# Natural token order for the x1 scratch, routed-row ids and output, and a reworked final stage with the pair sum on the tensor engine

A Trainium2 kernel in raw Bass, reviewed for correctness before it was run.

## The reference

~~~python
import numpy as np
import jax
import jax.numpy as jnp
def _softmax(x, axis=-1):
    return jax.nn.softmax(x, axis=axis)
def _gelu(x):
    return jax.nn.gelu(x, approximate=True)
def _silu(x):
    return jax.nn.silu(x)
def _sigmoid(x):
    return jax.nn.sigmoid(x)
def _layernorm(x, axis=-1, eps=1e-05):
    m = jnp.mean(x, axis=axis, keepdims=True)
    v = jnp.var(x, axis=axis, keepdims=True)
    return (x - m) / jnp.sqrt(v + eps)
def _scatter_add(tgt, idx, src, axis=0):
    return tgt.at[idx].add(src)
def _segment_sum(src, seg, n):
    return jax.ops.segment_sum(src, seg, n)
kernel_name = 'mk_seq_postln_d1_jaxref_r8_88af9b'
def setup_inputs(seed: int=0):
    np.random.seed(seed)
    _w = jnp.asarray
    def _L0_attn_setup():
        import jax, jax.numpy as jnp
        import numpy as np
        N_HEADS = 16
        MODEL_DIM = 128
        INPUT_DIM = 128
        HEAD_DIM = MODEL_DIM // N_HEADS
        key = jax.random.key(seed)
        k_x, k_wq, k_bq, k_wo, k_bo = jax.random.split(key, 5)
        B, S = (2, 256)
        x = jax.random.normal(k_x, (B, S, INPUT_DIM), dtype=jnp.float32)
        lim1 = 1.0 / np.sqrt(INPUT_DIM)
        w_qkv = jax.random.uniform(k_wq, (INPUT_DIM, 3 * MODEL_DIM), minval=-lim1, maxval=lim1, dtype=jnp.float32)
        b_qkv = jax.random.uniform(k_bq, (3 * MODEL_DIM,), minval=-lim1, maxval=lim1, dtype=jnp.float32)
        lim2 = 1.0 / np.sqrt(MODEL_DIM)
        w_out = jax.random.uniform(k_wo, (MODEL_DIM, MODEL_DIM), minval=-lim2, maxval=lim2, dtype=jnp.float32)
        b_out = jax.random.uniform(k_bo, (MODEL_DIM,), minval=-lim2, maxval=lim2, dtype=jnp.float32)
        return {'x': x, 'w_qkv': w_qkv, 'b_qkv': b_qkv, 'w_out': w_out, 'b_out': b_out}
    _L0_attn_in = _L0_attn_setup()
    def _L0_ffn_setup():
        import jax, jax.numpy as jnp
        import numpy as np
        D_MODEL, FF_DIM = (128, 256)
        N_SHARED, N_ROUTED, TOP_K = (1, 8, 2)
        BATCH, SEQ = (2, 256)
        key = jax.random.key(seed)
        ks = jax.random.split(key, 8)
        init = lambda k, shape: jax.random.normal(k, shape, jnp.float32) * 0.02
        x = jax.random.normal(ks[0], (BATCH, SEQ, D_MODEL), jnp.float32)
        Wg = init(ks[1], (D_MODEL, N_ROUTED))
        Ws1 = init(ks[2], (D_MODEL, FF_DIM))
        Ws3 = init(ks[3], (D_MODEL, FF_DIM))
        Ws2 = init(ks[4], (FF_DIM, D_MODEL))
        We1 = init(ks[5], (N_ROUTED, D_MODEL, FF_DIM))
        We3 = init(ks[6], (N_ROUTED, D_MODEL, FF_DIM))
        We2 = init(ks[7], (N_ROUTED, FF_DIM, D_MODEL))
        return {'x': x, 'Wg': Wg, 'Ws1': Ws1, 'Ws3': Ws3, 'Ws2': Ws2, 'We1': We1, 'We3': We3, 'We2': We2}
    _L0_ffn_in = _L0_ffn_setup()
    _d = {'L0_attn_x': _L0_attn_in['x'], 'L0_attn_w_qkv': _L0_attn_in['w_qkv'], 'L0_attn_b_qkv': _L0_attn_in['b_qkv'], 'L0_attn_w_out': _L0_attn_in['w_out'], 'L0_attn_b_out': _L0_attn_in['b_out'], 'L0_ffn_Wg': _L0_ffn_in['Wg'], 'L0_ffn_Ws1': _L0_ffn_in['Ws1'], 'L0_ffn_Ws3': _L0_ffn_in['Ws3'], 'L0_ffn_Ws2': _L0_ffn_in['Ws2'], 'L0_ffn_We1': _L0_ffn_in['We1'], 'L0_ffn_We3': _L0_ffn_in['We3'], 'L0_ffn_We2': _L0_ffn_in['We2']}
    _x0 = _d['L0_attn_x']
    _d['L0_attn_x'] = jax.random.normal(jax.random.fold_in(jax.random.key(seed), 1), (8, 512, 128), dtype=_x0.dtype)
    del _x0
    return _d
def reference(L0_attn_x, L0_attn_w_qkv, L0_attn_b_qkv, L0_attn_w_out, L0_attn_b_out, L0_ffn_Wg, L0_ffn_Ws1, L0_ffn_Ws3, L0_ffn_Ws2, L0_ffn_We1, L0_ffn_We3, L0_ffn_We2):
    def _L0_attn_ref(x, w_qkv, b_qkv, w_out, b_out):
        import jax, jax.numpy as jnp
        import numpy as np
        N_HEADS = 16
        MODEL_DIM = 128
        INPUT_DIM = 128
        HEAD_DIM = MODEL_DIM // N_HEADS
        B, S, _ = x.shape
        qkv = x @ w_qkv + b_qkv
        qkv = qkv.reshape(B, N_HEADS, S, 3 * HEAD_DIM)
        q, k, v = jnp.split(qkv, 3, axis=-1)
        scale = 1.0 / np.sqrt(HEAD_DIM).astype(np.float32)
        scores = jnp.einsum('bhqd,bhkd->bhqk', q, k) * scale
        attn = jax.nn.softmax(scores, axis=-1)
        vals = jnp.einsum('bhqk,bhkd->bhqd', attn, v)
        vals = vals.transpose(0, 2, 1, 3).reshape(B, S, N_HEADS * HEAD_DIM)
        return vals @ w_out + b_out
    def _L0_ffn_ref(x, Wg, Ws1, Ws3, Ws2, We1, We3, We2):
        import jax, jax.numpy as jnp
        import numpy as np
        D_MODEL, FF_DIM = (128, 256)
        N_SHARED, N_ROUTED, TOP_K = (1, 8, 2)
        BATCH, SEQ = (2, 256)
        B, S, d = x.shape
        E = Wg.shape[1]
        xf = x.reshape(-1, d)
        T = xf.shape[0]
        gates = jax.nn.sigmoid(xf @ Wg)
        vals, idx = jax.lax.top_k(gates, TOP_K)
        vals = vals / vals.sum(axis=-1, keepdims=True)
        w = jnp.zeros((T, E), x.dtype).at[jnp.arange(T)[:, None], idx].add(vals)
        shared = jax.nn.silu(xf @ Ws1) * (xf @ Ws3) @ Ws2
        h = jax.nn.silu(jnp.einsum('td,edf->tef', xf, We1)) * jnp.einsum('td,edf->tef', xf, We3)
        routed = jnp.einsum('tef,efd,te->td', h, We2, w)
        out = (shared + routed) / (N_SHARED + TOP_K)
        return out.reshape(B, S, d)
    x = L0_attn_x
    x = _layernorm(x + _L0_attn_ref(x, L0_attn_w_qkv, L0_attn_b_qkv, L0_attn_w_out, L0_attn_b_out), axis=-1)
    x = _layernorm(x + _L0_ffn_ref(x, L0_ffn_Wg, L0_ffn_Ws1, L0_ffn_Ws3, L0_ffn_Ws2, L0_ffn_We1, L0_ffn_We3, L0_ffn_We2), axis=-1)
    return x
_drawn_inputs = setup_inputs
def setup_inputs(seed=0):
    import zlib
    import numpy as np
    out = dict(_drawn_inputs(seed))
    spreads = {}
    factors = {'L0_attn_w_qkv': 3.569,
     'L0_attn_b_qkv': 6.055,
     'L0_attn_w_out': 3.353,
     'L0_ffn_Wg': 8.0,
     'L0_ffn_Ws1': 8.0,
     'L0_ffn_Ws3': 8.0,
     'L0_ffn_Ws2': 8.0,
     'L0_ffn_We1': 8.0,
     'L0_ffn_We3': 8.0,
     'L0_ffn_We2': 8.0}
    for name, (base, spread) in spreads.items():
        noise = np.random.default_rng([zlib.crc32(name.encode()), seed]).standard_normal(out[name].shape)
        drawn = base * np.exp(spread * noise) if base else spread * noise
        out[name] = jnp.asarray(drawn.astype(out[name].dtype))
    for name, factor in factors.items():
        out[name] = (out[name] * factor).astype(out[name].dtype)
    return out
~~~

## The kernel before

This version passed the check below.

Parts that the change does not touch are left out, as marked.

~~~python
from contextlib import ExitStack
import concourse.bass as bass
from concourse import mybir
F32 = mybir.dt.float32
F32R = mybir.dt.float32r
BF16 = mybir.dt.bfloat16
I32 = mybir.dt.int32
ALU = mybir.AluOpType
ACT = mybir.ActivationFunctionType
AX = mybir.AxisListType
P = 128
EPS = 1e-5
TOP_K = 2
class Jobs:
    def __init__(self, batches):
        self.quads = 4 * batches
        self.batches = batches
        self.index = {}
        n = 0
        for s in range(-4, self.quads + 4):
            for at in range(8):
                for kind in self.at(s // 4, s % 4, at):
# ... lines 23 to 53 left out
def layer(nc, x, w_qkv, b_qkv, w_out, b_out, wg, ws1, ws3, ws2, we1, we3, we2, out):
    B, S, D = x.shape
    E, _, F = we1.shape
    NC = 16
    HD = D // NC
    NCH = S // P
    QUADS = B * S // P
    TILES = QUADS
    SCALE = 1.0 / float(HD) ** 0.5
    KR = 9 * HD
    PR = 3 * HD
    K_ROWS = [(0, 0, 3), (PR, 1, 3), (PR + 2 * HD, 0, 1), (2 * PR, 2, 3), (2 * PR + HD, 0, 2)]
    STACK_DMAS = 3 + len(K_ROWS)
    KM = KR + 2
    NE = E + 1
    SLOTS = TILES * TOP_K + E
    ROW = D + 2
    NFC = F // P
    jobs = Jobs(B)
    SETUP_STEPS = 4
    CLEARS = 7
    ALONE = (mybir.EngineType.Pool, mybir.EngineType.SP)
    ctx = ExitStack()
    with ctx:
        def sb(name, shape, dt=F32):
            return ctx.enter_context(nc.sbuf_tensor(name, shape, dt))
        def psum(name, shape):
            return ctx.enter_context(nc.psum_tensor(name, shape, F32))
        def sem(name):
            return ctx.enter_context(nc.semaphore(name))
        parts_dram = nc.dram_tensor("parts_dram", (2, 2, 4, 3, P, 32), BF16).ap()
        x1_dram = nc.dram_tensor("x1_dram", (TILES * P, D), F32).ap()
        slots_dram = nc.dram_tensor("slots_dram", (SLOTS * P, ROW), F32).ap()
        y2_dram = nc.dram_tensor("y2_dram", (1 + TILES * P * TOP_K, D), F32).ap()
# ... lines 88 to 194 left out
        rden_done = sem("rden_done")
        xr_loaded = sem("xr_loaded")
        xres_done = sem("xres_done")
        stats_done = sem("stats_done")
        mv_done = sem("mv_done")
        veps_done = sem("veps_done")
        rstd_done = sem("rstd_done")
        x1_done = sem("x1_done")
        x1_stored = sem("x1_stored")
        rows_done = sem("rows_done")
        const_done = sem("const_done")
        route_step = sem("route_step")
        ids_done = sem("ids_done")
        scattered = sem("scattered")
        CLEARED = 16 * (SLOTS // 8)
        CONSTS = 8
        high_done = sem("high_done")
        low_done = sem("low_done")
        SPLIT_AT = QUADS - 2
        ROUTE_STEPS = 44
        CHOSEN = 14
        PLACED = 38
        def need(eng, s, value):
            if isinstance(value, int) and value <= 0:
                return
            eng.wait_ge(s, value)
            if not isinstance(value, int) and eng.engine in ALONE:
                eng.sem_inc(passed, 1)
        def has(b, i, ahead):
            return not isinstance(b, int) or 0 <= 4 * b + i + ahead < QUADS
        def finishing(b):
            return not isinstance(b, int) or 1 <= b <= B
        def routing(b):
            return not isinstance(b, int) or 2 <= b <= B
        def run_stages(eng, stage):
            for s in range(-4, 8):
                stage(s // 4, s % 4)
# ... lines 232 to 236 left out
        def choose(dve, b, at):
# ... lines 238 to 242 left out
            if at == 0:
                dve.tensor_scalar(tmp[:], ge[:], 1.0, None, ALU.add).then_inc(route_step, 1)
                done(1)
                dve.reciprocal(g[:], tmp[:]).then_inc(route_step, 1)
# ... lines 247 to 257 left out
            elif at == 3:
                done(6)
                dve.tensor_tensor(hot[:, 0], experts, per_tile(pick[:]), ALU.is_equal).then_inc(route_step, 1)
                done(7)
                dve.scalar_tensor_tensor(g2[:], hot[:, 0], -2.0, g[:], ALU.mult, ALU.add).then_inc(route_step, 1)
            elif at == 4:
                done(8)
# ... lines 265 to 273 left out
            elif at == 6:
                done(12)
                dve.tensor_tensor(hot[:, 1], experts, per_tile(pick[:]), ALU.is_equal).then_inc(route_step, 1)
                done(13)
                dve.tensor_tensor(both[:], hot[:, 0], hot[:, 1], ALU.add).then_inc(route_step, 1)
            else:
                dve.tensor_tensor(tot[:], top[:, 0, :], top[:, 1, :], ALU.add).then_inc(route_step, 1)
                done(15)
                dve.reciprocal(tot[:], tot[:]).then_inc(route_step, 1)
                done(16)
                need(dve, scattered, CLEARED + 16 * NCH * TOP_K * b)
                dve.scalar_tensor_tensor(rows[:, :, :, D + 1].rearrange("p t j -> p j t"), top[:],
                                         1.0 / (1 + TOP_K), tot[:, None, :].broadcast_to([P, TOP_K, NCH]),
                                         ALU.mult, ALU.mult).then_inc(route_step, 1)
        def read_counts(dve, b, bank, read):
            dve.wait_ge(route_step, ROUTE_STEPS * b + 17)
# ... lines 290 to 299 left out
        def place(dve, b, at):
# ... lines 301 to 306 left out
            if at == 0:
# ... lines 308 to 311 left out
                dve.tensor_tensor(fits[:], per_expert(room[:]), limits[:, None, :].broadcast_to([P, E, NCH]),
                                  ALU.add).then_inc(route_step, 1)
                done(19)
                dve.tensor_tensor(held2[:], held[:], cum[:, :, NCH - 1], ALU.add).then_inc(route_step, 1)
                done(21)
                dve.tensor_tensor(fits[:], per_expert(held2[:]), fits[:], ALU.is_gt).then_inc(route_step, 1)
                done(22)
                dve.tensor_reduce(more[:], fits[:], AX.X, ALU.add).then_inc(route_step, 1)
                dve.tensor_tensor(cum[:], cum[:], count[:], ALU.subtract).then_inc(route_step, 1)
            elif at == 1:
# ... lines 322 to 324 left out
                done(24)
                dve.tensor_tensor(cum[:], cum[:], per_expert(held[:]), ALU.add).then_inc(route_step, 1)
                done(25)
                dve.tensor_scalar(ends[:], ends[:], end[:, 0:1], None, ALU.add).then_inc(route_step, 1)
                done(26)
                dve.tensor_tensor(pos[:], before[:], cum[:].rearrange("p e t -> p t e"), ALU.add) \
                   .then_inc(route_step, 1)
            elif at == 2:
# ... lines 333 to 339 left out
                done(30)
                dve.tensor_tensor(pos[:], pos[:], by_tile(shift[:]), ALU.add).then_inc(route_step, 1)
                done(31)
                dve.tensor_tensor(shift2[:], shift2[:], shift[:], ALU.subtract).then_inc(route_step, 1)
            elif at == 3:
                done(33)
                dve.tensor_tensor(tmp[:], tmp[:], by_tile(shift2[:]), ALU.mult).then_inc(route_step, 1)
                done(34)
                dve.tensor_tensor(pos[:], pos[:], tmp[:], ALU.add).then_inc(route_step, 1)
                done(35)
                dve.tensor_tensor(sel[:], hot[:], pos[:, None].broadcast_to([P, TOP_K, NCH, E]), ALU.mult) \
                   .then_inc(route_step, 1)
                done(36)
                dve.tensor_reduce(slot[:], sel[:], AX.X, ALU.add).then_inc(route_step, 1)
                done(37)
                dve.tensor_copy(slot_i[:], slot[:]).then_inc(route_step, 1)
            else:
                dve.scalar_tensor_tensor(shift2[:], more[:], 0.0, shift2[:], ALU.is_gt, ALU.mult) \
                   .then_inc(route_step, 1)
                done(39)
                dve.tensor_tensor(shift[:], shift[:], shift2[:], ALU.add).then_inc(route_step, 1)
                dve.scalar_tensor_tensor(room[:], more[:], float(P), room[:], ALU.mult, ALU.add) \
                   .then_inc(route_step, 1)
                dve.tensor_copy(held[:], held2[:]).then_inc(route_step, 1)
                dve.tensor_copy(end[:], ends[:, E - 1:E]).then_inc(route_step, 1)
                dve.tensor_copy(all_ends[:, bass.ds(b, 1), :], ends[:, None, :]).then_inc(route_step, 1)
                done(ROUTE_STEPS)
        def copy_rows(pool, b):
            need(pool, x1_done, b + 1)
            need(pool, scattered, CLEARED + 16 * NCH * TOP_K * b)
            for j in range(TOP_K):
                pool.tensor_copy(rows[:, :, j, 0:D], x1[:]).then_inc(rows_done, 1)
            need(pool, ids_done, b + 1)
            pool.tensor_copy(rows[:, :, :, D], ids[:]).then_inc(rows_done, 1)
            need(pool, rows_done, 3 * (b + 1))
            pool.tensor_scalar(ids[:], ids[:], float(NCH * P * TOP_K), None, ALU.add).then_inc(ids_done, 1)
        def scatter_rows(pool, b, tiles):
            need(pool, route_step, ROUTE_STEPS * b + PLACED)
            for t in tiles:
                for j in range(TOP_K):
                    pool.indirect_dma_start(slots_dram, bass.IndirectOffsetOnAxis(ap=slot_i[:, j, t:t + 1], axis=0),
                                            rows[:, t, j, :], None).then_inc(scattered, 16)
        def count_rows(pe, bank):
            both_flat = both[:].rearrange("p t e -> p (t e)")
            pe.matmul(bank[:, 0:NCH * E], lower[:], both_flat, start=True, stop=True)
            return pe.matmul(bank[:, NCH * E:2 * NCH * E], ones[:], both_flat, start=True, stop=True)
        def pe_job(pe, kind, b, i):
# ... lines 387 to 428 left out
            elif kind == "gate":
                for c in range(NCH):
                    ins = pe.matmul(shared[:, c * E:(c + 1) * E], x1T[:, c * P:(c + 1) * P], w_g[:],
                                    start=True, stop=True)
            ins.then_inc(job_ready, 1)
        def act_job(act, kind, b, i):
            q = 4 * b + i
# ... lines 436 to 454 left out
            elif kind == "gate":
                need(act, route_step, ROUTE_STEPS * (b - 2) + 1)
                act.activation(ge[:].rearrange("p t e -> p (t e)"), shared[:, 0:NCH * E], ACT.Exp,
                               scale=-1.0).then_inc(job_read, 1)
        def dve_job(dve, kind, b, i):
            q = 4 * b + i
# ... lines 461 to 472 left out
            elif kind == "mT":
                need(dve, m_loaded, 32 * (q + 1))
                dve.tensor_scalar(m2[:, 0, :], shared[0:16, 0:P], -1.0, None, ALU.mult).then_inc(msplit_step, 1)
                need(dve, msplit_step, q + 2)
                dve.scalar_tensor_tensor(m2[:, 1, :], shared[0:16, 0:P], -1.0, m2[:, 0, :], ALU.mult,
                                         ALU.subtract).then_inc(job_read, 1)
            elif kind == "proj":
                dve.wait_ge(xres_done, b)
                need(dve, x1_done, b - 1)
                dve.tensor_tensor(res[:], shared[:].rearrange("p (q d) -> p q d", d=D), xres[:], ALU.add) \
                   .then_inc(job_read, 1)
        def statistics(dve, b, at):
            if at == 1:
                dve.wait_ge(job_read, jobs.number("proj", b, 2) + 1)
            if at in (1, 3):
                for c in range(at - 1, at + 1):
                    dve.bn_stats(stats[:, c, :], res[:, c, :]).then_inc(stats_done, 1)
            if at == 5:
                dve.wait_ge(stats_done, NCH * b)
                dve.sem_inc(passed, 1)
                for c in range(NCH):
                    dve.bn_aggr(mv[:, c, :], stats[:, c, :]).then_inc(mv_done, 1)
        def normalize(dve, b, at):
            if at == 1:
                dve.wait_ge(rstd_done, b)
                need(dve, x1_stored, 16 * (b - 1))
                need(dve, rows_done, 3 * (b - 1))
            if at in (1, 3):
                for c in range(at - 1, at + 1):
                    ins = dve.tensor_scalar(x1[:, c, :], res[:, c, :], mv[:, c, 0:1], rstd[:, c:c + 1],
                                            ALU.subtract, ALU.mult)
                if at == 3:
                    ins.then_inc(x1_done, 1)
        def deviation(pool, b):
            need(pool, mv_done, NCH * b)
            pool.tensor_scalar(veps[:], mv[:, :, 1], EPS, None, ALU.add).then_inc(veps_done, 1)
            need(pool, veps_done, b)
            pool.tensor_tensor(rstd[:], veps[:], half[:], ALU.pow).then_inc(rstd_done, 1)
        def store_x1(sp, b):
            need(sp, x1_done, b)
            sp.dma_start(x1_dram[bass.ds((b - 1) * 4 * P, 4 * P), :].rearrange("(q p) d -> p q d", p=P),
                         x1[:]).then_inc(x1_stored, 16)
        x_rows = x.rearrange("b s d -> (b s) d")
        x_perm = x.rearrange("b (t q l) d -> b l t q d", q=NCH, l=4)
        out_perm = out.rearrange("b (t q l) d -> b l t q d", q=NCH, l=4)
        def repeated(ap, n):
            return bass.AP(tensor=ap.tensor, offset=ap.offset, ap=[[0, n]] + [list(d) for d in ap.ap])
        NBUF = 8
        even = prob[:, 0].rearrange("p h c t -> p (h c t)")
        xsum = even[:, 0:TILES * D].rearrange("p (t d) -> p t d", d=D)
        eb = even[:, TILES * D:TILES * D + NBUF * ROW].rearrange("p (n d) -> p n d", d=ROW)
        block_loaded = [sem(f"block_loaded{n}") for n in range(NBUF)]
        part = ExitStack()
        attention = part.enter_context(nc.Block())
        @attention.sync
        def _(sp):
            sp.dma_start(w_raw[:], w_qkv.rearrange("i (c k d) -> i c k d", k=3, d=HD)).then_inc(qkv_loaded, 16)
            def load_x(b, i):
                if has(b, i, 2):
                    bb, ii = (b, i - 2) if i > 1 else (b - 1, i + 2)
                    need(sp, job_ready, jobs.number("xT", bb, ii) + 1)
                sp.dma_start(xin[:, i % 2, :], x_rows[bass.ds((4 * b + i + 4) * P, P), :]).then_inc(x_loaded[i % 2], 16)
            load_x(-1, 0)
            load_x(-1, 1)
# ... lines 537 to 541 left out
            for low in range(4):
                sp.dma_start(bv[32 * low:32 * low + 32], repeated(bias_low[low, 2], 32)).then_inc(w_loaded, 16)
            sp.dma_start(w_o[:], w_out).then_inc(w_loaded, 16)
            sp.dma_start(b_o[:], b_out.partition_broadcast(P)).then_inc(w_loaded, 16)
# ... lines 546 to 558 left out
            def stage(b, i):
# ... lines 560 to 578 left out
                    for row, i0, i1 in K_ROWS:
                        sp.dma_start(ks[row:row + HD * (i1 - i0), st],
                                     parts_dram[par, 1, :, i0:i1].rearrange("h i (d c) t -> (i d) h (c t)", d=HD)) \
                          .then_inc(stack_loaded[par], 16)
                if finishing(b) and i == 0:
                    if not isinstance(b, int) or b > 1:
                        need(sp, job_read, jobs.number("proj", b - 1, 2) + 1)
                    for low in range(4):
                        sp.dma_start(xres[32 * low:32 * low + 32], x_perm[b - 1, low]).then_inc(xr_loaded, 16)
                if finishing(b) and i == 3:
                    store_x1(sp, b)
                if isinstance(b, int) and 0 <= q < 8:
                    load_expert_weights(q)
            run_stages(sp, stage)
            need(sp, pv_done, QUADS - 1)
            need(sp, x1_stored, 16 * (B - 1))
            for r in range(NBUF):
                sp.dma_start(eb[:, r, 0:D], x1_dram[r * P:(r + 1) * P, :]).then_inc(block_loaded[r], 16)
        @attention.gpsimd
        def _(pool):
            pool.memset(ident[:], 0.0).then_inc(setup, 1)
            pool.wait_ge(setup, 1)
            pool.affine_select(out=ident[:], in_=ident[:], compare_op=ALU.not_equal, fill=1.0, base=0,
                               pattern=[[-1, P]], channel_multiplier=1).then_inc(setup, 1)
            pool.wait_ge(qkv_loaded, 16)
            pool.tensor_copy(wq[:].rearrange("p (d c) -> p c d", d=HD), w_raw[:, :, 0, :]).then_inc(setup, 1)
            pool.tensor_copy(wv[:], w_raw[:, :, 2, :]).then_inc(setup, 1)
            pool.wait_ge(cleared, CLEARS)
            pool.memset(v[:, :, :, :, HD:HD + 1], 1.0).then_inc(blank_done, 1)
            pool.memset(blank[:, :, D:D + 1], float(2 * TOP_K * TILES * P)).then_inc(blank_done, 1)
            def clear_slots(n):
                pool.wait_ge(blank_done, 2)
                pool.dma_start(slots_dram[n * 8 * P:(n + 1) * 8 * P, :].rearrange("(p r) d -> p r d", p=P),
                               blank[:]).then_inc(scattered, 16)
            def stage(b, i):
# ... lines 614 to 629 left out
                if has(b, i, 1):
# ... lines 631 to 633 left out
                    pool.tensor_tensor(v[:, (i + 1) % 2, :, :, 0:HD], v_raw[:],
                                       bv[:, None].broadcast_to([P, 4, NCH, HD]), ALU.add).then_inc(v_ready, 1)
                if routing(b) and i == 0:
                    copy_rows(pool, b - 2)
                if routing(b) and i >= 2 and not (isinstance(b, int) and b == B):
                    scatter_rows(pool, b - 2, range(2 * i - 4, 2 * i - 2))
                if finishing(b) and i == 0:
                    need(pool, xr_loaded, 64 * b)
                    pool.tensor_tensor(xres[:], xres[:], b_o[:, None, :].broadcast_to([P, NCH, D]), ALU.add) \
                        .then_inc(xres_done, 1)
                if isinstance(b, int) and -1 <= q < SLOTS // 8 - 1:
                    clear_slots(q + 1)
                if isinstance(b, int) and q == 0:
                    routing_constants()
                if isinstance(b, int) and b == 1 and i == 3:
                    pool.wait_ge(scattered, CLEARED)
            def routing_constants():
                pool.iota(iota_i[:], pattern=[[1, E]], base=0, channel_multiplier=0).then_inc(const_done, 1)
                pool.memset(ones[:], 1.0).then_inc(const_done, 1)
                pool.memset(after_tile0[:], 1.0).then_inc(const_done, 1)
                pool.iota(ids_i[:], pattern=[[TOP_K * P, NCH], [1, TOP_K]], base=1, channel_multiplier=TOP_K) \
                    .then_inc(const_done, 1)
                pool.wait_ge(const_done, 4)
                pool.affine_select(out=lower[:], in_=ones[:], compare_op=ALU.is_gt, fill=0.0, base=0,
                                   pattern=[[1, P]], channel_multiplier=-1).then_inc(const_done, 1)
                pool.tensor_copy(iota_e[:], iota_i[:]).then_inc(const_done, 1)
                pool.tensor_scalar(limits[:], iota_i[:, 0:NCH], float(P), None, ALU.mult).then_inc(const_done, 1)
                pool.memset(after_tile0[:, :, 0:1], 0.0).then_inc(const_done, 1)
                pool.tensor_copy(ids[:], ids_i[:]).then_inc(ids_done, 1)
            run_stages(pool, stage)
        @attention.scalar
        def _(act):
            act.wait_ge(qkv_loaded, 16)
            act.activation(wk[:].rearrange("p (d c) -> p c d", d=HD), w_raw[:, :, 1, :], ACT.Copy).then_inc(wk_done, 1)
            act.wait_ge(bias_loaded, 32)
            def stage(b, i):
                q = 4 * b + i
                if has(b, i, -2):
# ... lines 672 to 676 left out
                for j in range(4):
                    for u in range(2):
                        for c in range(2):
                            if has(b, i, 0):
# ... lines 681 to 683 left out
                                act.activation(prob[:, i % 2, j, 2 * u + c, :], scoreB[:, c], ACT.Exp,
                                               scale=SCALE).then_inc(exp_done, 1)
                        for kind in jobs.at(b, i, 2 * j + u):
                            if kind not in ("valsT", "proj", "mT", "counts"):
# ... lines 688 to 698 left out
        def _(dve):
# ... lines 700 to 705 left out
            def stage(b, i):
                q = 4 * b + i
                for at in range(8):
# ... lines 709 to 715 left out
                    if i == 0 and at % 2 and routing(b):
                        if at == 1:
                            dve.wait_ge(job_read, jobs.number("gate", b - 1, 3) + 1)
                            dve.wait_ge(const_done, CONSTS)
                        choose(dve, b - 2, at - 1)
                        choose(dve, b - 2, at)
# ... lines 722 to 735 left out
            dve.memset(ks[64:96, 1], 1.0).then_inc(ones_set, 1)
            dve.memset(half[:], -0.5).then_inc(cleared, 1)
            for state in (held, room, shift, end):
                dve.memset(state[:], 0.0).then_inc(cleared, 1)
# ... lines 740 to 745 left out
        def _(pe):
            pe.wait_ge(setup, 2)
            def stage(b, i):
# ... lines 749 to 751 left out
                def score_a(at, c):
                    if has(b, i, 2):
# ... lines 754 to 758 left out
                        if c == 1:
                            ins.then_inc(a_ready, 1)
                def score_b(at, c):
                    if has(b, i, 0):
# ... lines 763 to 768 left out
                for at in range(8):
# ... lines 770 to 776 left out
                    if u == 1 and has(b, i, -1):
# ... lines 778 to 784 left out
                        if j == 3:
                            ins.then_inc(pv_done, 1)
            run_stages(pe, stage)
        part.close()
        late = prob[:, 1].rearrange("p h c t -> p (h c t)")
        used = [0]
        def lb(shape, dt=F32):
            n = 1
            for d in shape:
# ... lines 794 to 815 left out
        BESIDE = {0: ("counts", "valsT"), 1: ("oT",), 2: ("proj",), 7: ("x1T",), 8: ("gate",)}
        STAGE_OF = {"counts": 1, "valsT": 1, "oT": 1, "proj": 2, "x1T": 3, "gate": 3}
        NB = TILES + SLOTS
        G = NB // NBUF
        G_SHARED = TILES // NBUF
# ... lines 821 to 837 left out
        y_stored = [sem(f"y_stored{n}") for n in range(NBUF)]
        def run_blocks(eng, block):
            def group(k):
                for r in range(NBUF):
# ... lines 842 to 855 left out
        def _(pool):
            pool.iota(block_no_i[:], pattern=[[0, 1]], base=0, channel_multiplier=1).then_inc(late_const, 1)
            pool.memset(turn[:], 1.0).then_inc(late_const, 1)
            pool.wait_ge(late_const, 2)
# ... lines 860 to 865 left out
            def block(k, r):
# ... lines 867 to 870 left out
                need(pool, y_stored[r], 16 * (k - G_SHARED))
                pool.tensor_copy(yrow_i[:, r:r + 1], eb[:, r, D:D + 1]).then_inc(yrow_done, 1)
                need(pool, yrow_done, n - TILES + 1)
                need(pool, y_done, n + 1)
                pool.indirect_dma_start(y2_dram, bass.IndirectOffsetOnAxis(ap=yrow_i[:, r:r + 1], axis=0),
                                        yo[:, r, :], None, bounds_check=TOP_K * TILES * P, oob_is_err=False) \
                    .then_inc(y_stored[r], 16)
            run_blocks(pool, block)
        @moe.sync
        def _(sp):
            def block(k, r):
                n = NBUF * k + r
                if not exists(k, r) or isinstance(k, int) and k == 0:
                    return
                if isinstance(k, int) and n == TILES - 5:
                    store_x1(sp, B)
                if isinstance(k, int) and n == TILES - 4:
                    sp.wait_ge(x1_stored, 16 * B)
                if exists(k, r, NBUF):
                    need(sp, ebT_ready, n - NBUF + 1)
                    need(sp, y_done, n - NBUF + 1)
                    if is_routed(k, r, NBUF):
                        need(sp, yrow_done, n - TILES - NBUF + 1)
                if not is_routed(k, r):
                    sp.dma_start(eb[:, r, 0:D], x1_dram[bass.ds(n * P, P), :]).then_inc(block_loaded[r], 16)
                else:
                    if isinstance(k, int) and n == TILES:
                        need(sp, scattered, CLEARED + 16 * TILES * TOP_K)
                    sp.dma_start(eb[:, r, :], slots_dram[bass.ds((n - TILES) * P, P), :]) \
                      .then_inc(block_loaded[r], 16)
            run_blocks(sp, block)
        @moe.vector
        def _(dve):
            def beside(n):
                if n == 0:
                    read_counts_job(dve, B)
                    dve_job(dve, "valsT", B, 1)
                elif n in (1, 2):
                    place(dve, B - 2, n - 1)
                elif n == 3:
# ... lines 911 to 933 left out
                elif n == 23:
                    dve.wait_ge(late_const, 4)
                    dve.scalar_tensor_tensor(passed_ends[:], all_ends[:], block_no[:, 0:1], turn[:], ALU.is_le,
                                             ALU.mult).then_inc(owner_done, 1)
                    dve.wait_ge(owner_done, 1)
                    dve.tensor_reduce(owner[:], passed_ends[:].rearrange("p b e -> p (b e)"), AX.X, ALU.add) \
# ... lines 940 to 950 left out
            def block(k, r):
# ... lines 952 to 961 left out
                if exists(k, r, 2) and not is_routed(k, r, 2):
                    dve.wait_ge(y_ready, n - 1)
                    dve.scalar_tensor_tensor(xsum[:, bass.ds(n - 2, 1), :], scoreB[:, r % 2, 0:D][:, None, :],
                                             1.0 / (1 + TOP_K), eb[:, (r - 2) % NBUF, None, 0:D],
                                             ALU.mult, ALU.add).then_inc(y_done, 1)
                if exists(k, r, -2):
                    ebT_lows(r + 2, n + 2)
# ... lines 969 to 972 left out
        def _(act):
            def ebT_highs(r, n):
                act.wait_ge(ebT_ready, n + 1)
                need(act, h_ready, n - 1)
                act.activation(ebT_high[:, r % 2, :], scoreA[:, 1, r % 2, 0:P], ACT.Copy).then_inc(ebT_high_done, 1)
            ebT_highs(0, 0)
            ebT_highs(1, 1)
            def block(k, r):
                n = NBUF * k + r
                if exists(k, r):
                    act.wait_ge(h_ready, n + 1)
                    need(act, gated_done, n - 1)
                    act.activation(silu[:, r % 2, :], scoreA[:, 0, r % 2, 0:F], ACT.Silu).then_inc(silu_done, 1)
                if exists(k, r, 2) and is_routed(k, r, 2):
                    c = (r - 2) % NBUF
# ... lines 988 to 990 left out
                    if isinstance(k, int) and n - 2 == TILES:
                        act.wait_ge(y_done, TILES)
                    act.activation(yo[:, c, :], scoreB[:, r % 2, 0:D], ACT.Copy,
                                   scale=eb[:, c, D + 1:D + 2]).then_inc(y_done, 1)
                if exists(k, r, -2):
                    ebT_highs(r + 2, n + 2)
# ... lines 997 to 1002 left out
        def _(pe):
# ... lines 1004 to 1011 left out
            def turn_block(k, r, n):
                pe.wait_ge(block_loaded[r % NBUF], 16 * (k + r // NBUF + 1))
                pe.transpose(scoreA[:, 1, r % 2, 0:P], eb[:, r % NBUF, 0:D], ident[:]).then_inc(ebT_ready, 1)
            def beside(n):
                for kind in BESIDE.get(n, ()):
# ... lines 1017 to 1021 left out
                if n == 24:
                    pe.wait_ge(counts_read, 1)
                    pe.wait_ge(owner_done, 2)
                    pe.transpose(late_owner, owner[:, 0:1], ident[:]).then_inc(owner_ready, 1)
                if n == TILES - 2:
                    pe.wait_ge(routed, 1)
# ... lines 1028 to 1032 left out
            def block(k, r):
# ... lines 1034 to 1043 left out
                if exists(k, r, 1):
                    pe.wait_ge(gated_done, n)
                    need(pe, gT_copied, n - 1)
                    for c in range(NFC):
                        ins = pe.transpose(pvp[:, c * P:(c + 1) * P], gated[:, (r - 1) % 2, c * P:(c + 1) * P],
                                           ident[:])
                    ins.then_inc(gT_ready, 1)
                if exists(k, r, 2):
                    e = expert(k, r, 2)
# ... lines 1053 to 1055 left out
                        pe.wait_ge(y_done, n - 3)
                    y = scoreB[:, r % 2, 0:D]
                    for c in range(NFC):
                        ins = pe.matmul(y, gatedT[:, r % 2, c * P:(c + 1) * P],
                                        w2_flat[:, bass.ds(e * NFC * D + c * D, D)],
                                        start=(c == 0), stop=(c == NFC - 1))
                    ins.then_inc(y_ready, 1)
                if exists(k, r, -2):
                    turn_block(k, r + 2, n + 2)
                if isinstance(k, int):
                    beside(n)
            run_blocks(pe, block)
        used[0] = 0
        ROOM = 4
        yb = lb([ROOM, 4, TOP_K, D])
        z = lb([ROOM, 4, D])
        fst = lb([ROOM, 4, 6])
        fmv = lb([ROOM, 4, 2])
        fve = lb([ROOM, 4])
        fneg = lb([ROOM, 4])
        frs = lb([ROOM, 4])
        fmr = lb([ROOM, 4])
        yb_loaded = [sem(f"yb_loaded{r}") for r in range(ROOM)]
        pair_done = sem("pair_done")
        z_done = sem("z_done")
        fstats_done = sem("fstats_done")
        fmv_done = sem("fmv_done")
        fve_done = sem("fve_done")
        frs_done = sem("frs_done")
        fmr_done = sem("fmr_done")
        norm_done = sem("norm_done")
        out_stored = [sem(f"out_stored{r}") for r in range(ROOM)]
        pool_stored = [sem(f"pool_stored{r}") for r in range(ROOM)]
        part.close()
        part = ExitStack()
        final = part.enter_context(nc.Block())
        y2_rows = y2_dram[1:1 + TOP_K * TILES * P, :].rearrange("(t p j) d -> p t (j d)", p=P, j=TOP_K)
        def store_rows(eng, n, low, stored):
            eng.dma_start(out_perm[n, low], z[32 * low:32 * low + 32, n % ROOM]).then_inc(stored[n % ROOM], 16)
        @final.sync
        def _(sp):
            for r in range(NBUF):
                need(sp, y_stored[r], 16 * (G - G_SHARED))
            def load(n):
                sp.dma_start(yb[:, n % ROOM].rearrange("p t j d -> p t (j d)"),
                             y2_rows[:, 4 * n:4 * n + 4, :]).then_inc(yb_loaded[n % ROOM], 16)
            for n in range(ROOM):
                load(n)
            for n in range(B):
                if n + ROOM < B:
                    need(sp, pair_done, n + 1)
                    load(n + ROOM)
                need(sp, norm_done, n + 1)
                for low in range(3):
                    store_rows(sp, n, low, out_stored)
            for r in range(ROOM):
                need(sp, out_stored[r], 48 * (B // ROOM))
                need(sp, pool_stored[r], 16 * (B // ROOM))
        @final.gpsimd
        def _(pool):
            for n in range(B + 1):
                r = n % ROOM
                if n < B:
                    need(pool, fmv_done, 4 * n + 4)
                    need(pool, norm_done, n - ROOM + 1)
                    pool.tensor_scalar(fve[:, r], fmv[:, r, :, 1], EPS, None, ALU.add).then_inc(fve_done, 1)
                    pool.tensor_scalar(fneg[:, r], fmv[:, r, :, 0], -1.0, None, ALU.mult).then_inc(fve_done, 1)
                    need(pool, fve_done, 2 * (n + 1))
                    pool.tensor_tensor(frs[:, r], fve[:, r], half[:], ALU.pow).then_inc(frs_done, 1)
                    need(pool, frs_done, n + 1)
                    pool.tensor_tensor(fmr[:, r], fneg[:, r], frs[:, r], ALU.mult).then_inc(fmr_done, 1)
                if n > 0:
                    need(pool, norm_done, n)
                    store_rows(pool, n - 1, 3, pool_stored)
        @final.scalar
        def _(act):
            for n in range(B):
                act.wait_ge(fmr_done, n + 1)
                r = n % ROOM
                for c in range(4):
                    ins = act.activation(z[:, r, c, :], z[:, r, c, :], ACT.Identity, scale=frs[:, r, c:c + 1],
                                         bias=fmr[:, r, c:c + 1])
                ins.then_inc(norm_done, 1)
        @final.vector
        def _(dve):
            for n in range(B):
                r = n % ROOM
                need(dve, yb_loaded[r], 16 * (n // ROOM + 1))
                need(dve, out_stored[r], 48 * (n // ROOM))
                need(dve, pool_stored[r], 16 * (n // ROOM))
                dve.tensor_tensor(z[:, r], yb[:, r, :, 0, :], yb[:, r, :, 1, :], ALU.add).then_inc(pair_done, 1)
                need(dve, pair_done, n + 1)
                dve.tensor_tensor(z[:, r], z[:, r], xsum[:, n * 4:n * 4 + 4, :], ALU.add).then_inc(z_done, 1)
                need(dve, z_done, n + 1)
                for c in range(4):
                    dve.bn_stats(fst[:, r, c, :], z[:, r, c, :]).then_inc(fstats_done, 1)
                dve.wait_ge(fstats_done, 4 * n + 4)
                need(dve, fmr_done, n - ROOM + 1)
                for c in range(4):
                    dve.bn_aggr(fmv[:, r, c, :], fst[:, r, c, :]).then_inc(fmv_done, 1)
        part.close()
_INS = ["L0_attn_x", "L0_attn_w_qkv", "L0_attn_b_qkv", "L0_attn_w_out", "L0_attn_b_out", "L0_ffn_Wg", "L0_ffn_Ws1",
        "L0_ffn_Ws3", "L0_ffn_Ws2", "L0_ffn_We1", "L0_ffn_We3", "L0_ffn_We2"]
def kernel(**inputs):
    import numpy as np
    import concourse.bacc as bacc
    from concourse.bass_utils import run_bass_kernel_spmd
    nc = bacc.Bacc("TRN2", target_bir_lowering=False, num_devices=1)
    arrays, args = {}, []
    for name in _INS:
        a = np.ascontiguousarray(inputs[name])
        arrays[f"in_{name}"] = a
        args.append(nc.dram_tensor(f"in_{name}", a.shape, mybir.dt.from_np(a.dtype), kind="ExternalInput").ap())
    out = nc.dram_tensor("out", inputs["L0_attn_x"].shape, F32, kind="ExternalOutput").ap()
# ... lines 1170 to 1173 left out
~~~

## The change

The change stores normalized attention rows to `x1_dram` in natural token order and gives each routed row an id in that order. The final stage can then load `y2_dram` and store `out` with long contiguous runs per partition. The final pair sum moves from the vector engine to PSUM accumulation through an identity matmul, except for the first batch. Six `z` buffers and delayed stores let the adds, statistics, normalization and DMAs of neighbouring batches overlap.

~~~diff
--- before.py
+++ after.py
@@ -206,9 +206,9 @@
         route_step = sem("route_step")
         ids_done = sem("ids_done")
         scattered = sem("scattered")
         CLEARED = 16 * (SLOTS // 8)
-        CONSTS = 8
+        CONSTS = 11
         high_done = sem("high_done")
         low_done = sem("low_done")
         SPLIT_AT = QUADS - 2
         ROUTE_STEPS = 44
@@ -494,9 +494,9 @@
                     dve.bn_aggr(mv[:, c, :], stats[:, c, :]).then_inc(mv_done, 1)
         def normalize(dve, b, at):
             if at == 1:
                 dve.wait_ge(rstd_done, b)
-                need(dve, x1_stored, 16 * (b - 1))
+                need(dve, x1_stored, 64 * (b - 1))
                 need(dve, rows_done, 3 * (b - 1))
             if at in (1, 3):
                 for c in range(at - 1, at + 1):
                     ins = dve.tensor_scalar(x1[:, c, :], res[:, c, :], mv[:, c, 0:1], rstd[:, c:c + 1],
@@ -509,13 +509,14 @@
             need(pool, veps_done, b)
             pool.tensor_tensor(rstd[:], veps[:], half[:], ALU.pow).then_inc(rstd_done, 1)
         def store_x1(sp, b):
             need(sp, x1_done, b)
-            sp.dma_start(x1_dram[bass.ds((b - 1) * 4 * P, 4 * P), :].rearrange("(q p) d -> p q d", p=P),
-                         x1[:]).then_inc(x1_stored, 16)
+            for low in range(4):
+                sp.dma_start(x1_perm[b - 1, low], x1[32 * low:32 * low + 32]).then_inc(x1_stored, 16)
         x_rows = x.rearrange("b s d -> (b s) d")
         x_perm = x.rearrange("b (t q l) d -> b l t q d", q=NCH, l=4)
-        out_perm = out.rearrange("b (t q l) d -> b l t q d", q=NCH, l=4)
+        x1_perm = x1_dram.rearrange("(b t q l) d -> b l t q d", t=32, q=NCH, l=4)
+        x1_blocks = x1_dram.rearrange("(b p c) d -> b c p d", p=P, c=NCH)
         def repeated(ap, n):
             return bass.AP(tensor=ap.tensor, offset=ap.offset, ap=[[0, n]] + [list(d) for d in ap.ap])
         NBUF = 8
         even = prob[:, 0].rearrange("p h c t -> p (h c t)")
@@ -590,11 +591,11 @@
                 if isinstance(b, int) and 0 <= q < 8:
                     load_expert_weights(q)
             run_stages(sp, stage)
             need(sp, pv_done, QUADS - 1)
-            need(sp, x1_stored, 16 * (B - 1))
+            need(sp, x1_stored, 64 * (B - 1))
             for r in range(NBUF):
-                sp.dma_start(eb[:, r, 0:D], x1_dram[r * P:(r + 1) * P, :]).then_inc(block_loaded[r], 16)
+                sp.dma_start(eb[:, r, 0:D], x1_blocks[r // NCH, r % NCH]).then_inc(block_loaded[r], 16)
         @attention.gpsimd
         def _(pool):
             pool.memset(ident[:], 0.0).then_inc(setup, 1)
             pool.wait_ge(setup, 1)
@@ -650,11 +651,13 @@
             def routing_constants():
                 pool.iota(iota_i[:], pattern=[[1, E]], base=0, channel_multiplier=0).then_inc(const_done, 1)
                 pool.memset(ones[:], 1.0).then_inc(const_done, 1)
                 pool.memset(after_tile0[:], 1.0).then_inc(const_done, 1)
-                pool.iota(ids_i[:], pattern=[[TOP_K * P, NCH], [1, TOP_K]], base=1, channel_multiplier=TOP_K) \
-                    .then_inc(const_done, 1)
-                pool.wait_ge(const_done, 4)
+                for low in range(4):
+                    pool.wait_ge(const_done, 3 + low)
+                    pool.iota(ids_i[32 * low:32 * low + 32], pattern=[[TOP_K * 4, NCH], [1, TOP_K]],
+                              base=1 + TOP_K * low, channel_multiplier=TOP_K * NC).then_inc(const_done, 1)
+                pool.wait_ge(const_done, 7)
                 pool.affine_select(out=lower[:], in_=ones[:], compare_op=ALU.is_gt, fill=0.0, base=0,
                                    pattern=[[1, P]], channel_multiplier=-1).then_inc(const_done, 1)
                 pool.tensor_copy(iota_e[:], iota_i[:]).then_inc(const_done, 1)
                 pool.tensor_scalar(limits[:], iota_i[:, 0:NCH], float(P), None, ALU.mult).then_inc(const_done, 1)
@@ -884,16 +887,16 @@
                     return
                 if isinstance(k, int) and n == TILES - 5:
                     store_x1(sp, B)
                 if isinstance(k, int) and n == TILES - 4:
-                    sp.wait_ge(x1_stored, 16 * B)
+                    sp.wait_ge(x1_stored, 64 * B)
                 if exists(k, r, NBUF):
                     need(sp, ebT_ready, n - NBUF + 1)
                     need(sp, y_done, n - NBUF + 1)
                     if is_routed(k, r, NBUF):
                         need(sp, yrow_done, n - TILES - NBUF + 1)
                 if not is_routed(k, r):
-                    sp.dma_start(eb[:, r, 0:D], x1_dram[bass.ds(n * P, P), :]).then_inc(block_loaded[r], 16)
+                    sp.dma_start(eb[:, r, 0:D], x1_blocks[n // NCH, n % NCH]).then_inc(block_loaded[r], 16)
                 else:
                     if isinstance(k, int) and n == TILES:
                         need(sp, scattered, CLEARED + 16 * TILES * TOP_K)
                     sp.dma_start(eb[:, r, :], slots_dram[bass.ds((n - TILES) * P, P), :]) \
@@ -1067,89 +1070,115 @@
             run_blocks(pe, block)
         used[0] = 0
         ROOM = 4
         yb = lb([ROOM, 4, TOP_K, D])
-        z = lb([ROOM, 4, D])
+        Z_ROOM = 6
+        z = lb([Z_ROOM, 4, D])
+        AHEAD = 2
+        BY_DVE = 1
         fst = lb([ROOM, 4, 6])
         fmv = lb([ROOM, 4, 2])
         fve = lb([ROOM, 4])
         fneg = lb([ROOM, 4])
         frs = lb([ROOM, 4])
         fmr = lb([ROOM, 4])
         yb_loaded = [sem(f"yb_loaded{r}") for r in range(ROOM)]
         pair_done = sem("pair_done")
+        dve_pair_done = sem("dve_pair_done")
         z_done = sem("z_done")
         fstats_done = sem("fstats_done")
         fmv_done = sem("fmv_done")
         fve_done = sem("fve_done")
         frs_done = sem("frs_done")
         fmr_done = sem("fmr_done")
         norm_done = sem("norm_done")
-        out_stored = [sem(f"out_stored{r}") for r in range(ROOM)]
-        pool_stored = [sem(f"pool_stored{r}") for r in range(ROOM)]
+        out_stored = [sem(f"out_stored{r}") for r in range(Z_ROOM)]
         part.close()
         part = ExitStack()
         final = part.enter_context(nc.Block())
-        y2_rows = y2_dram[1:1 + TOP_K * TILES * P, :].rearrange("(t p j) d -> p t (j d)", p=P, j=TOP_K)
-        def store_rows(eng, n, low, stored):
-            eng.dma_start(out_perm[n, low], z[32 * low:32 * low + 32, n % ROOM]).then_inc(stored[n % ROOM], 16)
+        y2_rows = y2_dram[1:1 + TOP_K * TILES * P, :].rearrange("(b p c j) d -> b p (c j d)", p=P, c=NCH, j=TOP_K)
+        out_rows = out.rearrange("b (p c) d -> b p (c d)", p=P)
+        sums = scoreA[:].rearrange("p a b x -> p (a b) x")
         @final.sync
         def _(sp):
             for r in range(NBUF):
                 need(sp, y_stored[r], 16 * (G - G_SHARED))
             def load(n):
-                sp.dma_start(yb[:, n % ROOM].rearrange("p t j d -> p t (j d)"),
-                             y2_rows[:, 4 * n:4 * n + 4, :]).then_inc(yb_loaded[n % ROOM], 16)
+                sp.dma_start(yb[:, n % ROOM].rearrange("p c j d -> p (c j d)"), y2_rows[n]) \
+                  .then_inc(yb_loaded[n % ROOM], 16)
+            def store(n):
+                sp.wait_ge(norm_done, n + 1)
+                sp.dma_start(out_rows[n], z[:, n % Z_ROOM].rearrange("p c d -> p (c d)")) \
+                  .then_inc(out_stored[n % Z_ROOM], 16)
             for n in range(ROOM):
                 load(n)
+            for n in range(ROOM, B + ROOM):
+                if n < B:
+                    if n - ROOM < BY_DVE:
+                        sp.wait_ge(dve_pair_done, n - ROOM + 1)
+                    else:
+                        sp.wait_ge(pair_done, n - ROOM - BY_DVE + 1)
+                    load(n)
+                if n >= ROOM + AHEAD:
+                    store(n - ROOM - AHEAD)
+            for n in range(B - AHEAD, B):
+                store(n)
             for n in range(B):
-                if n + ROOM < B:
-                    need(sp, pair_done, n + 1)
-                    load(n + ROOM)
-                need(sp, norm_done, n + 1)
-                for low in range(3):
-                    store_rows(sp, n, low, out_stored)
-            for r in range(ROOM):
-                need(sp, out_stored[r], 48 * (B // ROOM))
-                need(sp, pool_stored[r], 16 * (B // ROOM))
+                need(sp, out_stored[n % Z_ROOM], 16 * (n // Z_ROOM + 1))
         @final.gpsimd
         def _(pool):
-            for n in range(B + 1):
+            for n in range(B):
                 r = n % ROOM
-                if n < B:
-                    need(pool, fmv_done, 4 * n + 4)
-                    need(pool, norm_done, n - ROOM + 1)
-                    pool.tensor_scalar(fve[:, r], fmv[:, r, :, 1], EPS, None, ALU.add).then_inc(fve_done, 1)
-                    pool.tensor_scalar(fneg[:, r], fmv[:, r, :, 0], -1.0, None, ALU.mult).then_inc(fve_done, 1)
-                    need(pool, fve_done, 2 * (n + 1))
-                    pool.tensor_tensor(frs[:, r], fve[:, r], half[:], ALU.pow).then_inc(frs_done, 1)
-                    need(pool, frs_done, n + 1)
-                    pool.tensor_tensor(fmr[:, r], fneg[:, r], frs[:, r], ALU.mult).then_inc(fmr_done, 1)
-                if n > 0:
-                    need(pool, norm_done, n)
-                    store_rows(pool, n - 1, 3, pool_stored)
+                need(pool, fmv_done, 4 * n + 4)
+                need(pool, norm_done, n - ROOM + 1)
+                pool.tensor_scalar(fve[:, r], fmv[:, r, :, 1], EPS, None, ALU.add).then_inc(fve_done, 1)
+                pool.tensor_scalar(fneg[:, r], fmv[:, r, :, 0], -1.0, None, ALU.mult).then_inc(fve_done, 1)
+                need(pool, fve_done, 2 * (n + 1))
+                pool.tensor_tensor(frs[:, r], fve[:, r], half[:], ALU.pow).then_inc(frs_done, 1)
+                need(pool, frs_done, n + 1)
+                pool.tensor_tensor(fmr[:, r], fneg[:, r], frs[:, r], ALU.mult).then_inc(fmr_done, 1)
+        @final.tensor
+        def _(pe):
+            for n in range(BY_DVE, B):
+                r = n % ROOM
+                pe.wait_ge(yb_loaded[r], 16 * (n // ROOM + 1))
+                need(pe, z_done, n - ROOM + 1)
+                for j in range(TOP_K):
+                    ins = pe.matmul(sums[:, r].rearrange("p (c d) -> p c d", d=D), ident[:], yb[:, r, :, j, :],
+                                    start=(j == 0), stop=(j == TOP_K - 1))
+                ins.then_inc(pair_done, 1)
         @final.scalar
         def _(act):
             for n in range(B):
                 act.wait_ge(fmr_done, n + 1)
                 r = n % ROOM
                 for c in range(4):
-                    ins = act.activation(z[:, r, c, :], z[:, r, c, :], ACT.Identity, scale=frs[:, r, c:c + 1],
+                    ins = act.activation(z[:, n % Z_ROOM, c, :], z[:, n % Z_ROOM, c, :], ACT.Identity, scale=frs[:, r, c:c + 1],
                                          bias=fmr[:, r, c:c + 1])
                 ins.then_inc(norm_done, 1)
         @final.vector
         def _(dve):
+            def add(n):
+                to = z[:, n % Z_ROOM]
+                need(dve, out_stored[n % Z_ROOM], 16 * (n // Z_ROOM))
+                if n < BY_DVE:
+                    dve.wait_ge(yb_loaded[n], 16)
+                    dve.tensor_tensor(to, yb[:, n, :, 0, :], yb[:, n, :, 1, :], ALU.add).then_inc(dve_pair_done, 1)
+                    dve.wait_ge(dve_pair_done, n + 1)
+                    pair = to
+                else:
+                    dve.wait_ge(pair_done, n - BY_DVE + 1)
+                    pair = sums[:, n % ROOM].rearrange("p (c d) -> p c d", d=D)
+                dve.tensor_tensor(to, pair, xsum[:, n * 4:n * 4 + 4, :], ALU.add).then_inc(z_done, 1)
             for n in range(B):
                 r = n % ROOM
-                need(dve, yb_loaded[r], 16 * (n // ROOM + 1))
-                need(dve, out_stored[r], 48 * (n // ROOM))
-                need(dve, pool_stored[r], 16 * (n // ROOM))
-                dve.tensor_tensor(z[:, r], yb[:, r, :, 0, :], yb[:, r, :, 1, :], ALU.add).then_inc(pair_done, 1)
-                need(dve, pair_done, n + 1)
-                dve.tensor_tensor(z[:, r], z[:, r], xsum[:, n * 4:n * 4 + 4, :], ALU.add).then_inc(z_done, 1)
-                need(dve, z_done, n + 1)
+                if n <= BY_DVE:
+                    add(n)
+                dve.wait_ge(z_done, n + 1)
                 for c in range(4):
-                    dve.bn_stats(fst[:, r, c, :], z[:, r, c, :]).then_inc(fstats_done, 1)
+                    dve.bn_stats(fst[:, r, c, :], z[:, n % Z_ROOM, c, :]).then_inc(fstats_done, 1)
+                if BY_DVE <= n < B - 1:
+                    add(n + 1)
                 dve.wait_ge(fstats_done, 4 * n + 4)
                 need(dve, fmr_done, n - ROOM + 1)
                 for c in range(4):
                     dve.bn_aggr(fmv[:, r, c, :], fst[:, r, c, :]).then_inc(fmv_done, 1)
~~~

## The check

The check is the build for the chip, then a run in the instruction-level simulator with its race detector on. The run must end, and the outputs must be finite and agree with the reference within bounds. The ways it can end:

A. it passes
B. a data race: two accesses to the same memory (SBUF, PSUM or DRAM) that nothing orders, a PSUM bank conflict among them
C. a semaphore race: a wait that different increments can meet, or an increment or clear that is not ordered with a wait and can change what the wait sees
D. deadlock or hang: instructions wait on each other for ever, whether the build finds the cycle, the simulator stops, or the run times out
E. NaN or inf turns up in an output or on the way
F. wrong values: finite, but they differ from the reference by more than the check allows
G. a read of memory that was never written or still holds another tile's data, or an access out of bounds
H. the build refuses the kernel: no space, an operand or instruction that the hardware rules do not allow, or a check of the builder such as low-precision accumulation
I. the chip stops the program with an error

## The review, before the run

Sizes: B=8, NCH=4, TILES=32, TOP_K=2, NBUF=8, ROOM=4, Z_ROOM=6, AHEAD=2, BY_DVE=1.

**Token order.**
- SBUF `x1` at partition 32·low+t, column q holds token 16t+4q+low, as the `x_perm` load of `xres` sets it. `x1_perm` writes the same mapping.
- `x1_blocks[n // NCH, n % NCH]` puts token 4p+c on partition p, so `xsum[:, 4b+c]` holds token 4p+c of batch b.
- The ids need 1+2(16t+4q+low)+j. The iota gives base 1+2·low, steps 8 and 1, and channel multiplier 32, which matches. The per-batch increment stays 1024.
- `y2_rows` reads row 1+2(512b+4p+c)+j and `out_rows` writes row 4p+c. All agree.
- The block loads use integer `n`. The `beside` work at n=0 through 30 requires integer `k` for every shared group.

This relies on iota counting channels from the start of its 32-partition slice. It is the place that deserves the least trust, because no shown line proves it. An absolute channel would add 1024·low to the ids and give wrong rows.

**Constants.** Three increments, four chained iotas (waits 3 to 6), a wait for 7, then four more increments make 11. `CONSTS = 11` agrees.

**`x1_stored`.** Each batch adds 4×16=64. At `normalize(b)` exactly 64(b−1) increments have been issued, since the next store needs `x1_done` b. No later DMA can fill the count early. The SP waits of 64·7 and 64·8 cover the loads for n<28 and n≥28.

**`yb`.**
- Load 4 waits `dve_pair_done` 1. Loads 5, 6 and 7 wait `pair_done` 1, 2 and 3, the readers of buffers 1, 2 and 3.
- PE waits `yb_loaded` at 16, then 32, and the second DMA is issued only after the first was consumed.
- The first loads still follow all the `y_stored` waits, so old `yo` bytes in the shared region are finished.

**PSUM.** `sums` is the four banks of `scoreA`, free after the previous block. A batch writes 512 fp32, exactly one bank, with start at j=0 and stop at j=1. Batch 5 reuses bank 1 after `z_done` 2, batch 6 bank 2 after 3, and batch 7 bank 3 after 4. Bank 0 is first used at batch 4. The DVE add takes only one PSUM input, within the limit in the Trainium skill's "PSUM — Partial Sum Buffer".

**`z`.** Batches 6 and 7 reuse slots 0 and 1 after `out_stored` reaches 16. ACT normalizes after `fmr_done`, which follows `bn_aggr`, which waits for all four `bn_stats`. The store waits `norm_done`. Stores 0 to 5 are issued in the loop and 6 and 7 after it. The closing waits are 32 for slots 0 and 1 and 16 for the others.

**`fst`.** `bn_stats(n)` overwrites what `bn_aggr(n-4)` read, and the old `out_stored` wait that covered this is gone. DVE has still waited for `bn_stats(n-1)`, which is later in its queue than that aggregate. The previous version already relied on a last instruction's increment covering earlier ones, in `ins.then_inc(norm_done, 1)`. This is safe. `fmv` is guarded by `fmr_done`, and `frs` and `fmr` by `norm_done`.

**Deadlock.** Add 6 runs in DVE iteration 5 and needs store 0. That store needs `pair_done` 2 and `norm_done` 1, both from earlier work. Add 7 needs store 1, likewise available. No cycle exists.

**Space.** `yb` 4096 + `z` 3072 + small 192 = 7360 floats. The attention indices give half of `prob` as 4×4×512=8192, so it fits. One semaphore fewer is allocated.

**Build and numerics.** The 512-column fp32 moving operand has shape [128,4,128], matching the output. That is within the 512-column limit in the skill's "TensorE: Matmul & The Clock Gate". Every y2 row that `y2_rows` reads is written once, so the identity product meets no unwritten data. Adding through the identity changes rounding at most slightly.

Chances: A 87, B 4, C 1, D 1, E 1, F 3, G 1, H 2, I 0.

Forecast: A

## The result

The version passed the check.

## Which parts matter

Each of these was run through the same check:

- the change without its part at lines 654 to 895 (from `pool.iota(ids_i[:], pattern=[[TOP_K * P, NCH], [1, TOP_K]], base=1, ch`) of the kernel before: deadlocked ("DeadlockException: Deadlock detected! / simulate(): machine quiescent with 9 timeline(s) still parked — deadlock: /   core 0 I-1436: parked on SemWait { wait: SyncWait { sync_type: semaphore, id: 124, ant_name: Some("b_ready"), wait_mode: sem_ge_reg, wait_value: None, wait_reg: Some("Activation_tmp_1433") }, receive_overhead_ns: 8 }")

## Why

**Constant count.** `CONSTS = 11` must equal what `routing_constants` raises. The new code makes three increments, then four iotas chained by `pool.wait_ge(const_done, 3 + low)`. After `pool.wait_ge(const_done, 7)` come four more, which makes eleven.

The run with a part left out tests this. With the single old iota back, Pool raises 3 + 1 + 4 = 8, while `CONSTS` stays 11. In code order the provider comes first: Pool runs `routing_constants()` at `q == 0`. The waiter comes later: DVE runs `dve.wait_ge(const_done, CONSTS)` at `at == 1` of a stage where `routing(b)` holds, with b at least 2. Pool does not wait for DVE there; it simply has no increment left, so DVE stops for good.

The tool text names Activation parked on `b_ready`, not this wait. That it lies downstream of DVE is inferred, because the lines that raise `b_ready` are left out.

**Row ids.** The review's weakest place was whether an iota into `ids_i[32 * low:32 * low + 32]` counts channels from the slice's start. If it counted from partition 0, ids would be 1024·low too large and `y2_dram` rows would land in other batches. The full pass shows that in the simulator it counts from the slice. The run with a part left out says nothing on this, since it has the old unsliced iota and stops before any output.

**Token order of x1.** `x1_perm` stores partition 32·low+t, column q as token 16t+4q+low. `x1_blocks[n // NCH, n % NCH]` reads token 4p+c, and `y2_rows` and `out_rows` use the same order. The removed part also held the second `x1_blocks` load and the wait of `64 * B`. With the old load kept, blocks from n=8 on would mix two orders and `xsum` would pair the wrong rows. With the old `16 * B` = 128, two batches' stores would already meet the wait, so the last loads could run ahead of their data. Neither slip was run alone; the deadlock hides both.

**Store of x1 against its overwrite.** Each batch now adds 4 × 16. `need(dve, x1_stored, 64 * (b - 1))` asks for every increment of all earlier batches, and the next store cannot be issued before `x1_done` reaches b. A wait left at `16 * (b - 1)` could pass with a store still reading `x1` (not run).

**PSUM sums.** `sums[:, r]` is one bank of 512 fp32 columns. `need(pe, z_done, n - ROOM + 1)` lets batches 5, 6 and 7 reuse banks 1, 2 and 3 only after the DVE read them. DVE reads after `dve.wait_ge(pair_done, n - BY_DVE + 1)`. An offset one too small would let PE write while DVE reads (not run).

**Six z slots and delayed stores.** Batches 6 and 7 reuse slots 0 and 1 under `need(dve, out_stored[n % Z_ROOM], 16 * (n // Z_ROOM))`. SP issues store 0 in trip n=6 of its loop, after waits that earlier batches satisfy. DVE reaches add 6 in its trip 5 and waits there for store 0. The store therefore does not wait for add 6, and no cycle closes.

**Not settled.** The final stage, the `x1_stored` factors and the `x1_blocks` loads were not taken out one by one. For them the evidence is the single full pass plus the printed waits.

## On a chip

The pass is from the simulator; nothing shown ran on a chip. The skill page on PSUM says two engines on one bank and quadrant at once raise a hardware error, so the `z_done` and `pair_done` waits around `sums` must hold there too. Nothing shown gives the timing of the new final stage.

## The review in hindsight

The forecast was right. It rested on tracing the token order and on counting each changed semaphore against its waits, as in: "Three increments, four chained iotas (waits 3 to 6), a wait for 7, then four more increments make 11." The run with a part left out confirms that this count matters, because eight increments against eleven deadlocked.

The review also put its doubt in a sensible place, the channel base of the sliced iota, and worked out the consequence as 1024·low. No printed line could close that doubt; the full pass does, for the simulator.

One small gap: the review says `scoreA` is "free after the previous block" without quoting what orders the last block's PSUM reads before the first matmul of `final`. One printed support is indirect. The first `yb` loads follow all the `y_stored` waits, and PE waits for `yb_loaded` before it writes.

## What to carry to other kernels

When a change splits one instruction or DMA into several that each raise the same semaphore, recount every wait on it, including those in other engines and later blocks. The run with eight increments against a wait for eleven deadlocked, and the report named another engine's wait, so do not stop at the parked instruction it prints; check the counts too. Each DMA completion here adds 16, so four DMAs in place of one turn the factor 16 in each wait on that semaphore into 64; check too that no later DMA on that semaphore can fill the count early.
